# A change to a kernel

A Trainium2 kernel in raw Bass. Each change is traced through the code before it is run; then its result is given, and at the end why.

## The inputs

The reference program's inputs, by name, type and shape:

~~~text
L0_attn_x: float32 [4, 1024, 128]
L0_attn_slope_rate: float32 [8, 1, 1]
L0_attn_qkvu_w: float32 [512, 128]
L0_attn_qkvu_b: float32 [512]
L0_attn_out_w: float32 [128, 128]
L0_attn_out_b: float32 [128]
L0_attn_theta: float32 [8, 1, 16]
L0_ffn_wqkv: float32 [2, 128, 1536]
L0_ffn_q_scale: float32 [2, 64]
L0_ffn_k_scale: float32 [2, 64]
L0_ffn_wo: float32 [2, 512, 128]
L0_ffn_ln_g: float32 [2, 128]
L0_ffn_ln_b: float32 [2, 128]
L0_ffn_w1: float32 [2, 128, 682]
L0_ffn_b1: float32 [2, 682]
L0_ffn_w2: float32 [2, 341, 128]
L0_ffn_b2: float32 [2, 128]
L1_attn_wave_w: float32 [16, 128]
L1_attn_wave_b: float32 [16]
L1_attn_kernel_w: float32 [512, 128]
L1_attn_kernel_b: float32 [512]
L1_attn_out_w: float32 [128, 128]
L1_ffn_gate_w: float32 [128, 8]
L1_ffn_gate_b: float32 [8]
L1_ffn_w1: float32 [8, 128, 128]
L1_ffn_b1: float32 [8, 128]
L1_ffn_w2: float32 [8, 128, 128]
L1_ffn_b2: float32 [8, 128]
L1_ffn_w3: float32 [8, 128, 128]
L1_ffn_b3: float32 [8, 128]
~~~

## The kernel

This version passes the check below. Parts that the changes do not touch are left out, as marked.

~~~python
import math
from contextlib import ExitStack
import concourse.bass as bass
from concourse import mybir
F32 = mybir.dt.float32
BF16 = mybir.dt.bfloat16
I32 = mybir.dt.int32
U32 = mybir.dt.uint32
ALU = mybir.AluOpType
ACT = mybir.ActivationFunctionType
AXX = mybir.AxisListType.X
P = 128
B, N, D = 4, 1024, 128
T = N // P
BLK = 512
J = N // BLK
TB = BLK // P
LN_EPS = 1e-5
H, HD = 8, 16
G = 2
# ... lines 21 to 23 left out
ROUND = 12582912.0
LAYERS, HB, DH, WIN = 2, 8, 64, 64
INNER = HB * DH
PAIRS = HB // 2
# ... lines 28 to 30 left out
HALF = P // 2
MASKED = -1e30
S, KS = 33, 64
CW = 2 * H + H * S
SC = 3
NCH = S // SC
CHUNKS = T * NCH
# ... lines 38 to 43 stand in the diff
    return bass.AP(tensor=tensor_ap.tensor, offset=tensor_ap.offset, ap=[tensor_ap.ap[0]] + [list(d) for d in dims])
def plan(keys):
    where, turns, nxt = {}, {}, {}
    for key, pool in keys:
# ... lines 48 to 51 left out
        turns[bank] = turns.get(bank, 0) + 1
    return where, turns
PROJ, SCORE, TURN, CB = ("pa", "pb"), ("sc",), ("ta", "tb"), ("c0", "c1")
# ... lines 55 to 66 stand in the diff
    return norm_steps(2 + 2 * l + j) + [("ff", l, j, f) for f in range(FB)] + [("down", l, j)]
def opening_steps():
    steps = [("xT",)] + [("kq", i) for i in range(2 * J * G)] + [("vu",), ("kt",), ("KV",), ("E", 0)]
# ... lines 70 to 74 left out
def first_times(e):
    at, opening, out = AT[e], opening_steps(), []
    for i, step in enumerate(opening):
        out.append((-2.0 - OPENING * (1 - i / len(opening)) + at["opening"], step))
    for l in range(LAYERS):
        for what, phase in at.items():
            if what not in ("wo", "opening", "dense"):
                out += [(SECOND_LAYER * l + t + phase, (what, l, t)) for t in range(T)]
        for j in range(J):
            end = SECOND_LAYER * l + TB * j + TB - 1 + AT["pe"]["wo"]
# ... lines 85 to 103 stand in the diff
            if n % NCH == NCH // 2 and n // NCH + 1 < T:
                steps.append(("w", n // NCH + 1))
        if n >= LAG:
            steps.append(("acc", n - LAG))
# ... lines 108 to 114 stand in the diff
QA = QL + E_
def expert_part(q):
# ... lines 117 to 125 left out
        for lag, what in enumerate(stages):
# ... lines 127 to 129 left out
def merge(main, side):
    out, done = [], 0
    for i, step in enumerate(main):
        out.append(step)
        while done < len(side) and (done + 1) * len(main) <= (i + 1) * len(side):
            out.append(side[done])
# ... lines 136 to 151 stand in the diff
    "vu": lambda: [(("vu", p), PROJ) for p in range(T // 2)],
    "kt": lambda: [(("kt", p), TURN) for p in range(T // 2)],
    "KV": lambda: [(("KV", j), TURN) for j in range(J)],
# ... lines 155 to 160 left out
    "shift": lambda l, j: [], "rn": lambda l, t: [], "rot": lambda l, t: [], "X": lambda l, n: [],
    "proj": lambda l, t: [(("qp", l, t), PROJ), (("kp", l, t), PROJ)],
    "v": lambda l, t: [(("vp", l, t), PROJ)],
# ... lines 164 to 180 stand in the diff
MOE_KEYS = {
    "soft": lambda m: [(("pT", m), MOE_BANKS)],
# ... lines 183 to 189 left out
def second_keys():
    return [k for what, *n in SECOND for k in SECOND_KEYS[what](*n)]
def moe_keys():
# ... lines 193 to 204 stand in the diff
    cd_where, cd_turns = plan(second_keys())
    m_where, m_turns = plan(moe_keys())
    where = {**ab_where, **cd_where}
    turns = {**ab_turns, **cd_turns}
    with ExitStack() as ctx:
        def sb(name, shape, dt=F32):
            return ctx.enter_context(nc.sbuf_tensor(name, shape, dt))
        psum = {n: ctx.enter_context(nc.psum_tensor(n, [P, BLK], F32)) for n in ("pa", "pb", "ta", "tb", "c0", "c1")}
        psum["sc"] = ctx.enter_context(nc.psum_tensor("sc", [P, 2, BLK], F32))
# ... lines 214 to 217 left out
        wo = sb("wo", [P, LAYERS, 4, D])
# ... lines 219 to 226 left out
        ident = sb("ident", [P, P])
# ... lines 228 to 234 left out
        rot = sb("rot", [P, LAYERS, T, 2, 2, DH])
        cb = sb("cb", [P, CW])
        sidx = sb("sidx", [P, S])
        base = sb("base", [P, T])
# ... lines 239 to 243 left out
        def col(i, rows=P):
# ... lines 245 to 247 left out
        xm = sb("xm", [P, 1 + N])
        x2 = xm[:, 1:1 + N]
        x2tok = sb("x2tok", [P, T, D])
# ... lines 251 to 260 left out
        def part(which, *shape):
            n = 1
            for s in shape:
                n *= s
            at = used[which]
            used[which] = at + n
            v = (pool_c if which == "c" else pool_a)[:, at:at + n]
            if len(shape) == 1:
                return v
            names = " ".join(f"d{i}" for i in range(len(shape)))
            return v.rearrange(f"p ({names}) -> p {names}", **{f"d{i}": s for i, s in enumerate(shape)})
# ... lines 272 to 277 left out
        KV = part("a", T, D)
# ... lines 279 to 287 left out
        qn = part("b", 2, HB, DH)
        r2 = part("b", 2, HB, DH)
# ... lines 290 to 300 stand in the diff
        rsum = sb("rsum", [P, 2, HB])
        rinv = sb("rinv", [P, 2, HB])
        wk = part("c", T, CW)
        sgt = part("c", 2, T, H)
        fp = part("c", 4, T)
        pos = part("c", T, S)
        lo = part("c", T, S)
        tmp = pos
        frac = part("c", T * S, 2)
        idx = sb("idx", [P, T, S], U32)
# ... lines 311 to 313 left out
        cT = part("c", BLK)
# ... lines 315 to 317 left out
        x3 = x2tok
# ... lines 319 to 356 left out
        table = nc.dram_tensor("rows_of_x2", (N + 1, 2 * D), F32, kind="Internal").ap()
        x3_dram = nc.dram_tensor("x3_of_all", (B * N, D), F32, kind="Internal").ap()
        PER = {
# ... lines 360 to 369 stand in the diff
        MOE = {n: ctx.enter_context(nc.semaphore(f"d_{n}")) for n in ("x3", "max", "exp", "rank", "relu", "experts", "sum")}
        filled = {n: ctx.enter_context(nc.semaphore(f"{n}_filled")) for n in psum}
# ... lines 372 to 375 left out
        def reach(eng, sem, value):
            if not isinstance(value, int) or value > 0:
                eng.wait_ge(sem, value)
                if not isinstance(value, int) and eng in (nc.gpsimd, nc.sync):
# ... lines 380 to 385 stand in the diff
            bank, n = where[key]
            reach(eng, filled[bank], (b + (bank in CB)) * turns[bank] + n + 1)
            return psum[bank]
        def wait_drained(eng, key, b):
            bank, n = where[key]
            reach(eng, drained[bank], (b + (bank in CB)) * turns[bank] + n + 1)
        def wait_free(eng, key, b):
            bank, n = where[key]
            reach(eng, drained[bank], (b + (bank in CB)) * turns[bank] + n)
            return psum[bank]
        def full(key):
            return filled[where[key][0]]
        def empty(key):
            return drained[where[key][0]]
# ... lines 400 to 406 left out
        def moe_free(eng, *key):
            bank, n = m_where[key]
            eng.wait_ge(drained[bank], B * turns[bank] + n)
            return psum[bank]
        def moe_full(*key):
            return filled[m_where[key][0]]
# ... lines 413 to 424 stand in the diff
                if part_ == "second":
                    second(B - 1, *s)
                else:
                    moe(*s)
        def chunk_added(eng, b, n):
            if n % BCH == BCH - 1:
                wait_filled(eng, ("sum", n // BCH), b)
            else:
                wait(eng, "c_acc", b, n + 1 - n // BCH)
# ... lines 434 to 439 left out
        def _(sp):
            sp.wait_ge(setup["ready"], 1)
            def first(b, what, *a):
                if what == "xT":
                    wait_drained(sp, ("xT", J - 1), b - 1)
                    sp.dma_start(xtok[:], A["batch"](A["x"], b)).then_inc(SEM["x_loaded"], 16)
                elif what == "v":
                    l, n = a
                    wait_drained(sp, ("vp", l, n), b)
                    i = T * l + n
# ... lines 450 to 468 stand in the diff
                    wait_drained(sp, ("xT", J - 1), B - 1)
                sp.dma_start(xtok[:], A["batch"](x3_dram, m)).then_inc(MOE["x3"], 16)
            def moe(what, *a):
# ... lines 472 to 479 left out
            for dst, src in weight_loads:
                sp.dma_start(dst, src).then_inc(loaded, 16)
            run(sp, first, second, moe)
# ... lines 483 to 489 stand in the diff
            for name in sorted(AHEAD):
# ... lines 491 to 502 left out
            pool.wait_ge(setup["pool"], 1)
# ... lines 504 to 511 stand in the diff
                        gat[:, n % GB, s, :], None, table,
# ... lines 513 to 527 stand in the diff
                            ap3(frac[:, S * t:, c], [[2, S], [0, H]]), ALU.mult)
                    ins.then_inc(SEM["c_w"], 1)
# ... lines 530 to 533 left out
            def moe(what, *a):
# ... lines 535 to 537 left out
        def _(act):
# ... lines 539 to 546 left out
            def log_exp():
                nc.scalar.preload_act_table_set("natural_log_exp_and_others")
            def copy_out(key, dst, b, view=None):
                src = wait_filled(act, key, b)
                nc.scalar.copy(dst, src[:, :] if view is None else view(src)).then_inc(empty(key), 1)
            def tiles(n):
                return lambda s: s[:, :].rearrange("p (a b) -> p a b", a=n)
            def first(b, what, *a):
# ... lines 555 to 578 left out
                elif what == "mean":
                    m, = a
                    wait_drained(act, ("mean", m), b)
                    nc.scalar.activation(lnq[:, m % 2, :], lnc[:, m % 2, :], ACT.Square).then_inc(SEM["ln_square"], 1)
                elif what == "var":
                    m, = a
                    src = wait_filled(act, ("var", m), b)
                    nc.scalar.activation(lnq[:, m % 2, :], src[:, :], ACT.Ln, bias=col(EPS)).then_inc(empty(("var", m)), 1)
# ... lines 587 to 593 stand in the diff
                    i = T * l + n
# ... lines 595 to 613 left out
                elif what == "X":
# ... lines 615 to 621 left out
                    ins.then_inc(empty(("S", l, n)), 1)
                elif what == "P":
                    l, n = a
# ... lines 625 to 634 stand in the diff
                    src = wait_filled(act, key, b)
                    if f == 2:
                        wait_drained(act, ("up", l, j, 0), b)
                    nc.scalar.activation(gel(l, j, f)[0:w], src[0:w, :], ACT.Gelu, bias=col(BG + FB * l + f, w)).then_inc(empty(key), 1)
                    if f == FB - 1:
                        log_exp()
# ... lines 641 to 655 stand in the diff
                    j, = a
                    src = wait_filled(act, ("co", j), b)
                    nc.scalar.activation(zc[:], src[:, :].rearrange("p (a b) -> p a b", a=TB), ACT.Silu).then_inc(empty(("co", j)), 1)
                    log_exp()
                    token_rstd(SEM["c_rstd"], lambda: wait(act, "c_bn", b, T * (j + 1)), lambda: wait(act, "c_rstd", b, 2 * j + 1), TB * j)
            def moe(what, *a):
# ... lines 662 to 711 left out
        def _(dve):
# ... lines 713 to 732 left out
            def shift(dst, src, j, sem):
                V.tensor_copy(dst[0:64], src[0:64, 1 + BLK * j:1 + BLK * (j + 1)]).then_inc(SEM[sem], 1)
                V.tensor_copy(dst[64:P], src[64:P, BLK * j:BLK * (j + 1)]).then_inc(SEM[sem], 1)
# ... lines 736 to 744 left out
            def first(b, what, *a):
# ... lines 746 to 784 left out
                elif what == "y":
# ... lines 786 to 788 left out
                    V.tensor_scalar(ms, ss1[:, 0, :], 1.0 / D, RMS_EPS, ALU.mult, ALU.add).then_inc(SEM["a_newton"], 1)
                    wait(dve, "a_newton", b, 1)
                    polish(ss1[:, 2, :], ms, newt[:, 0:T], SEM["a_newton"], lambda k: wait(dve, "a_newton", b, 1 + k))
                    for t in range(T):
                        ins = V.scalar_tensor_tensor(y[:, t, :], att[:, t // TB, P * (t % TB):P * (t % TB + 1)], ss1[:, 2, t:t + 1],
# ... lines 794 to 799 left out
                elif what == "mean":
                    m, = a
                    src = block_of(x1 if m < 2 else xb, m % 2)
                    if 2 <= m < 6:
                        l, j = divmod(m - 2, 2)
                        wait_drained(dve, ("wo", l, j), b)
# ... lines 806 to 813 stand in the diff
                    mean = wait_filled(dve, ("mean", m), b)
# ... lines 815 to 826 stand in the diff
                    if l == 0:
                        wait(dve, "ln_out", b, j + 1)
# ... lines 829 to 842 left out
                elif what == "S":
                    l, n = a
                    sc = wait_filled(dve, ("S", l, n), b)
                    V.tensor_reduce(nmax[:, n % 2], sc[:, :, :].rearrange("p e (r k) -> p e r k", r=PAIRS), AXX, ALU.max,
                                    negate=True).then_inc(SEM["b_max"], 1)
                elif what == "R":
                    l, n = a
                    wait_drained(dve, ("S", l, n), b)
# ... lines 851 to 862 stand in the diff
                    V.tensor_tensor(block_of(xm, j), src[:, :], block_of((x1, xb)[l], j), ALU.add).then_inc(empty(("wo", l, j)), 1)
# ... lines 864 to 878 left out
                        V.tensor_tensor(dst, dst, block_of(x1, j), ALU.add).then_inc(SEM["f_res"], 1)
# ... lines 880 to 887 left out
            def rotate(b, l, t):
                i = T * l + t
                wait_drained(dve, ("kp", l, t), b)
                for s in range(2):
                    at, o = 32 * s, 32 * (1 - s)
# ... lines 893 to 901 left out
            def token_polish(at, sem, done):
                ts = slice(at, at + TB)
                V.tensor_scalar(rst[:, 0, ts], mv[:, ts, 1], LN_EPS, None, ALU.add).then_inc(sem, 1)
                done(1)
                polish(rst[:, 1, ts], rst[:, 0, ts], newt[:, 0:TB], sem, lambda k: done(1 + k))
# ... lines 907 to 916 stand in the diff
                    if c == 0:
                        wait(dve, "c_w", b, t + 1)
                    wait(dve, f"c_gather{n % GB}", b, 16 * SC * (n // GB + 1))
                    g4 = gat[:, n % GB].rearrange("p s (c h d) -> p (s c) h d", c=2, h=H)
                    wv = ap3(wlh[:, t % 2, SC * c, 0, :], [[H, 2 * SC], [1, H], [0, HD]])
                    V.tensor_tensor(g4, g4, wv, ALU.mult).then_inc(SEM["c_prod"], 1)
                elif what == "co":
                    j, = a
                    wait_drained(dve, ("co", j), b)
                    V.tensor_tensor(zc[:], zc[:], x2tok[:, TB * j:TB * (j + 1), :], ALU.add).then_inc(SEM["c_z"], 1)
                    wait(dve, "c_z", b, j + 1)
                    for t in range(TB * j, TB * (j + 1)):
                        V.bn_stats(bn[:, t, :], zc[:, t % TB, :]).then_inc(SEM["c_bn"], 1)
                    wait(dve, "c_bn", b, T * j + TB)
                    apart(dve)
                    for t in range(TB * j, TB * (j + 1)):
# ... lines 933 to 940 stand in the diff
                if what == "soft":
                    m, = a
                    moe_drained(dve, "lg", m, J - 1)
                    V.tensor_reduce(lgs[:, m, 0:1], lgS(m), AXX, ALU.max, negate=True).then_inc(MOE["max"], 1)
# ... lines 945 to 952 left out
                elif what == "y":
                    q, = a
# ... lines 955 to 978 stand in the diff
                moe_drained(dve, "pT", m)
                def step(i, ins):
                    ins.then_inc(MOE["rank"], 1)
                    dve.wait_ge(MOE["rank"], 7 * m + i)
# ... lines 983 to 1018 left out
        def _(pe):
# ... lines 1020 to 1023 left out
            PE = nc.tensor
            mm = PE.matmul
            def turn_tiles(out, src, n=TB):
                for i in range(n):
                    ins = PE.transpose(out[:, P * i:P * (i + 1)], src(i), ident[:])
                return ins
            def first(b, what, *a):
# ... lines 1031 to 1105 left out
                elif what == "mean":
                    m, = a
                    src = block_of(x1 if m < 2 else xb, m % 2)
                    if m < 2:
# ... lines 1110 to 1116 stand in the diff
                    out = wait_free(pe, ("mean", m), b)
# ... lines 1118 to 1124 stand in the diff
                    l, n = a
                    wait(pe, "b_shift", b, 4 * l + 2 * (n // TB) + 2)
# ... lines 1127 to 1138 left out
                elif what == "P":
                    l, n = a
                    wait_drained(pe, ("S", l, n), b)
# ... lines 1142 to 1156 stand in the diff
                    apart(pe)
                    wait(pe, f"b_mix{n % 2}", b, 32 * ((T * l + n) // 2 + 1))
                    out = wait_free(pe, ("O", l, n), b)
                    for pr in range(PAIRS):
# ... lines 1161 to 1172 stand in the diff
                    ins.then_inc(full(("wo", l, n)), 1)
                elif what == "ff":
# ... lines 1175 to 1194 left out
            def scores(b, l, t):
# ... lines 1196 to 1199 left out
                for pr in range(PAIRS):
                    for half in range(2):
                        first_, second_ = t % 2, (t - 1 + half) % 2
                        for e in range(2):
                            rows = slice(DH * e, DH * (e + 1))
                            keys = ap3(keyT[rows, 0, first_, pr, :], [[(2 + second_ - first_) * PAIRS * HALF, 2], [1, HALF]])
                            ins = mm(out[HALF * half:HALF * (half + 1), e, P * pr:P * (pr + 1)], qTs[rows, t % 2, pr, HALF * half:HALF * (half + 1)],
                                     keys, start=False, stop=(pr == PAIRS - 1), skip_group_check=True)
                ins.then_inc(full(("S", l, t)), 1)
# ... lines 1209 to 1215 stand in the diff
                    t, = a
                    out = wait_free(pe, ("wk", t), b)
                    mm(out[:, 0:CW], x2[:, P * t:P * (t + 1)], wc[:], start=True, stop=True).then_inc(full(("wk", t)), 1)
# ... lines 1219 to 1239 left out
            def moe(what, *a):
# ... lines 1241 to 1331 left out
def kernel(**inputs):
# ... lines 1333 to 1337 left out
    rows = np.array([(4 * g + r) * HD + d for g in range(G) for r in range(4) for _ in range(2) for d in range(HD)])
# ... lines 1339 to 1375 left out
    turn = (np.arange(DH) + DH // 2) % DH
    host["qkscale"] = c(np.stack([np.stack([qs, ks], 1), np.stack([qs[:, turn], ks[:, turn]], 1)], 1).reshape(LAYERS * 256))
    f4 = np.float32
# ... lines 1379 to 1391 left out
    half, i, k = np.arange(P)[:, None] // WIN, np.arange(P)[:, None] % WIN, np.arange(P)[None]
# ... lines 1393 to 1405 left out
    arrays, dram = {}, {}
    for name, a in host.items():
        arrays[f"in_{name}"] = a
        dram[name] = nc.dram_tensor(f"in_{name}", a.shape, mybir.dt.from_np(a.dtype), kind="ExternalInput").ap()
# ... lines 1410 to 1412 left out
    def loads(v):
        full = lambda n: (v[n][:], dram[n])
        out_ = [full(n) for n in ("ident", "cols", "kqb", "wkq", "wvu", "slope_c", "blockd", "ow1", "wqkv", "wo", "w1", "w2", "wc", "ow2",
                                  "gw", "gb", "band", "base")]
# ... lines 1417 to 1422 stand in the diff
        return out_
    def batch_of(t, b):
        rows_ = t[b * N:(b + 1) * N] if isinstance(b, int) else t[bass.ds(b * N, N)]
        return rows_.rearrange("(t p) d -> p t d", p=P)
    A = {"x": dram["x"].rearrange("b n d -> (b n) d"), "loads": loads, "batch": batch_of, "flat": lambda t: t,
# ... lines 1428 to 1433 left out
~~~

## The check

Each version is built for the chip and then run in the instruction-level simulator with its race detector on. The run must end, and the outputs must be finite and agree with the reference within bounds. A version can fail by a data race, a semaphore race, a deadlock, NaN or inf, wrong values, a read of memory that it has not written, or a refusal by the build. The simulator fills memory that was never written with NaN and refuses most reads of bytes that still belong to an earlier tile. The race detector takes semaphore waits and drains, with what follows from them, as order. Queue order serves between TensorE's matmuls and transposes, except in the row-tile case below; on another engine it does not order a compute instruction's write after an earlier compute instruction's read, whatever the distance. It also counts as data races, when nothing orders them, two engines on one PSUM bank and 32-partition quadrant, reads included; two matmuls from different row tiles of one tiling mode into one bank and quadrant; and two Pool instructions in which different Q7 cores both read or both write the same 16 partitions, the cores being counted from each operand's start partition. A wait on an engine's compute instruction covers its earlier compute instructions. Most reads of SBUF or PSUM bytes last written under another tensor's name are refused, padding included.

## Change 1, to the kernel above

~~~diff
--- before.py
+++ after.py
@@ -38,6 +38,8 @@
 BCH = TB * NCH
 GB = 5
 LAG = 2
+AHEAD_CHUNKS = 12
+HALF_TABLE = 2 * NCH - 1
 E_ = 8
 EARLY = B - 1
 def ap3(tensor_ap, dims):
@@ -55,12 +57,15 @@
 OPENING = 6.0
 SECOND_LAYER = 9.0
 AT = {
-    "pe": {"proj": -2.0, "S": 0.1, "O": 1.45, "wo": 1.48, "turn": -0.5, "v": -0.3, "P": 0.8, "R": 0.9, "opening": 0.0, "dense": 0.0},
-    "act": {"proj": -2.0, "rn": -1.8, "X": 0.3, "turn": -0.5, "v": -0.3, "P": 0.8, "R": 0.9, "opening": 0.0, "dense": 0.0},
-    "dve": {"proj": -2.0, "S": 0.1, "rn": -1.8, "O": 1.45, "wo": 1.48, "rot": -1.4, "R": 0.9, "opening": 0.0, "dense": 0.0},
+    "pe": {"proj": -2.0, "S": 0.1, "O": 1.45, "wo": 1.83, "turn": -0.5, "v": -0.3, "P": 0.8, "oT": 1.75, "opening": 0.0, "dense": 0.0},
+    "act": {"proj": -2.0, "rn": -1.8, "X": 0.3, "turn": -0.5, "v": -0.3, "P": 0.8, "oT": 1.75, "opening": 0.0, "dense": 0.0},
+    "dve": {"proj": -2.0, "S": 0.1, "rn": -1.8, "O": 1.45, "wo": 1.83, "rot": -1.4, "R": 0.9, "opening": 0.0, "dense": 0.0},
 }
 DENSE = (0.5, 0.65, 0.8)
-HEAD_AT, GATHER_AT, GATHER_END = -8.0, -6.0, 19.5
+HEAD_AT, GATHER_AT, GATHER_END = -8.0, -5.0, 15.0
+NEXT_AT, NEXT_GATHER, NEXT_END = 17.3, 18.8, 21.3
+SUM_LAG = 0.4
+NORMS = (0, 1, 2, 3, 4, 6, 5, 7)
 def norm_steps(m):
     return [("mean", m), ("var", m)]
 def feed_forward_steps(l, j):
@@ -85,19 +90,42 @@
             if e != "act":
                 out.append((end - AT["pe"]["wo"] + at["wo"], ("wo", l, j)))
             steps = feed_forward_steps(l, j)
-            if l == LAYERS - 1 and j == J - 1:
-                steps[3:3] = [("mean", 6)]
-                steps[5:5] = [("var", 6)]
-                steps += norm_steps(7)
+            if l == LAYERS - 1:
+                steps += norm_steps(6 + j)
             for k, step in enumerate(steps):
                 out.append((math.ceil(end) + k // len(DENSE) + DENSE[k % len(DENSE)] + at["dense"], step))
             if l == 0:
                 out.append((out[-1][0] + 0.1, ("shift", 1, j)))
+    out += next_times(SECOND, {"acc": SUM_LAG})
     return sorted(out, key=lambda x: x[0])
+def next_times(steps, lag):
+    out = []
+    for i, (what, *a) in enumerate(steps[:HEAD]):
+        out.append((NEXT_AT + (NEXT_GATHER - NEXT_AT) * i / HEAD, (what, *a)))
+    for what, *a in steps[HEAD:]:
+        if what in ("g", "w", "acc") and when(what, *a) < AHEAD_CHUNKS:
+            out.append((NEXT_GATHER + (NEXT_END - NEXT_GATHER) * when(what, *a) / AHEAD_CHUNKS + lag.get(what, 0), (what, *a)))
+    return out
+def late_times(steps, lag):
+    out = []
+    late = second_head(1)
+    for i, (what, *a) in enumerate(late):
+        out.append((HEAD_AT + (GATHER_AT - HEAD_AT) * i / len(late), (what, *a)))
+    for what, *a in steps[HEAD:]:
+        if what not in ("x2t", "wk", "pos") and when(what, *a) >= AHEAD_CHUNKS:
+            n = when(what, *a) - AHEAD_CHUNKS
+            out.append((GATHER_AT + (GATHER_END - GATHER_AT) * n / (CHUNKS - AHEAD_CHUNKS) + lag.get(what, 0), (what, *a)))
+    return out
+def when(what, *a):
+    if what == "w":
+        return NCH * (a[0] - 1) + NCH // 2
+    return BCH * (a[0] + 1) - 1 if what in ("cT", "co") else a[0]
 def first_steps(e):
     return [step for _, step in first_times(e)]
+def second_head(j):
+    return [("x2t", j)] + [("wk", t) for t in range(TB * j, TB * (j + 1))] + [("pos", j)]
 def second_steps():
-    steps = [("x2t", j) for j in range(J)] + [("wk", t) for t in range(T)] + [("pos",), ("w", 0)]
+    steps = second_head(0) + [("w", 0)]
     for n in range(CHUNKS + LAG):
         if n < CHUNKS:
             steps.append(("g", n))
@@ -108,7 +136,10 @@
             if (n - LAG + 1) % BCH == 0:
                 j = (n - LAG) // BCH
                 steps += [("cT", j), ("co", j)]
+        if n == HALF_TABLE - GB:
+            steps += second_head(1)
     return steps
+HEAD = 2 + TB + 1
 CLEAR = 12
 QE = E_ * EARLY * J
 QL = QE + E_
@@ -136,16 +167,18 @@
             done += 1
     return out + side[done:]
 def tail_steps():
-    second = [("second", *x) for x in SECOND]
+    done = {step for _, step in next_times(SECOND, {})}
+    late = second_head(1)
+    second = [("second", *x) for x in late + [x for x in SECOND if x not in done and x not in late]]
     beside = [s for m in range(EARLY) for s in gating_steps(m)] + moe_steps(0, QE, ("h1", "h2", "y", "vs"))
     beside += [("x3T", EARLY, 0), ("lg", EARLY, 0)] + moe_steps(QE, QL, ("h1", "h2", "y"))
     last = moe_steps(QL, QA, ("h1", "h2", "y"))
     behind = [("x3T", EARLY, 1), ("lg", EARLY, 1)] + last[:3] + [("soft", EARLY), ("rank", EARLY)] + last[3:]
     behind += [("vs", q) for q in range(QE, QA)] + [("iT", EARLY)]
     k = len(second) - CLEAR
-    return second[:HEAD] + merge(second[HEAD:k], [("moe", *x) for x in beside]) + second[k:] + [("moe", *x) for x in behind]
-FIRST, SECOND = {e: first_steps(e) for e in AT}, second_steps()
-HEAD = 2 + T + 2
+    return second[:len(late)] + merge(second[len(late):k], [("moe", *x) for x in beside]) + second[k:] + [("moe", *x) for x in behind]
+SECOND = second_steps()
+FIRST = {e: first_steps(e) for e in AT}
 FIRST_KEYS = {
     "xT": lambda: [(("xT", j), PROJ) for j in range(J)],
     "kq": lambda i: [(("kq", i), PROJ)],
@@ -164,17 +197,23 @@
     "turn": lambda l, t: [(("qT", l, t), TURN), (("kT", l, t), TURN)],
     "S": lambda l, t: [(("S", l, t), SCORE)],
     "P": lambda l, t: [(("PT", l, t, i), TURN) for i in range(2)],
-    "R": lambda l, t: [(("rb", l, t), TURN)],
+    "R": lambda l, t: [],
+    "oT": lambda l, t: [(("oT", l, t), TURN)],
     "O": lambda l, t: [(("O", l, t), TURN)],
     "wo": lambda l, j: [(("wo", l, j), PROJ)],
     "ff": lambda l, j, f: [(("gate", l, j, f), PROJ), (("up", l, j, f), PROJ)],
     "down": lambda l, j: [(("down", l, j), PROJ)],
+    "x2t": lambda j: [(("x2t", j), PROJ)],
+    "wk": lambda t: [(("wk", t), PROJ)],
+    "pos": lambda j: [], "w": lambda t: [], "g": lambda n: [], "acc": lambda n: [],
 }
+AHEAD_STEPS = ("x2t", "wk", "pos", "w", "g", "acc")
 SECOND_KEYS = {
-    "pos": lambda: [], "w": lambda t: [], "g": lambda n: [], "cT": lambda j: [],
+    "x2t": lambda j: [(("x2t", j), ("c1",))] if j else [],
+    "wk": lambda t: [(("wk", t), ("c1",))] if t >= TB else [],
+    "pos": lambda j: [], "w": lambda t: [], "g": lambda n: [], "cT": lambda j: [],
     "acc": lambda n: [(("sum", n // BCH), ("c0",))] if n % BCH == 0 else [],
     "co": lambda j: [(("co", j), ("c1",))],
-    **{k: (lambda k: lambda i: [((k, i), CB)])(k) for k in ("x2t", "wk")},
 }
 MOE_BANKS = ("pa", "pb", "ta", "tb")
 FINAL = ("c0", "c1", "pa", "pb", "ta", "tb", "c0", "c1")
@@ -193,12 +232,8 @@
     return [k for part_, what, *n in tail_steps() if part_ == "moe" for k in MOE_KEYS[what](*n)]
 def both_steps(e):
     out = [(time, ("first", *step)) for time, step in first_times(e)]
-    for i, step in enumerate(SECOND):
-        if i < HEAD:
-            time = HEAD_AT + (GATHER_AT - HEAD_AT) * i / HEAD
-        else:
-            time = GATHER_AT + (GATHER_END - GATHER_AT) * (i - HEAD) / (len(SECOND) - HEAD)
-        out.append((time, ("second", *step)))
+    lag = {"acc": SUM_LAG, "cT": SUM_LAG + 0.05, "co": SUM_LAG + 0.1}
+    out += [(time, ("second", *step)) for time, step in late_times(SECOND, lag)]
     return [step for _, step in sorted(out, key=lambda x: x[0])]
 def build(nc, A):
     ab_where, ab_turns = plan(first_keys())
@@ -290,11 +325,12 @@
         qk = part("b", 2, INNER)
         qTs = part("b", 2, PAIRS, P)
         PT = part("b", 2, PAIRS, 2, P)
-        rb = part("b", INNER)
+        otok = part("b", INNER)
         oT = part("b", 4, BLK)
         h2 = part("b", BLK)
         hn = h2
         up = sb("up", [P, FB, BLK])
+        edge = sb("edge", [P, 1])
         ssq = sb("ssq", [P, 2, 2, 16])
         newt = sb("newt", [P, 16])
         nmax = sb("nmax", [P, 2, 2, PAIRS])
@@ -360,10 +396,10 @@
             "x_loaded": 16, "a_rot": 8, "a_scan": 16, "a_state": 2, "a_square": 8, "a_rstd": 2,
             "ln_square": 8, "ln_rstd": 8, "ln_out": 8,
             "b_shift": 8, "b_square": 32, "b_ss": 32, "b_rn": 32, "b_cos": 16, "b_sin": 32, "b_qk": 16,
-            "b_max": 16, "b_recip": 16, "b_mix0": 256, "b_mix1": 256, "b_newton": 48, "a_newton": 4, "c_newton": 8, "f_shift": 8, "f_hn": 4, "f_res": 2,
-            "c_silu": 1, "c_act": 2, "c_pos": 13, "c_w": T, "c_table": 64, "c_prod": CHUNKS, "c_acc": CHUNKS - J,
+            "b_max": 16, "b_recip": 16, "b_mix0": 256, "b_mix1": 256, "b_newton": 48, "a_newton": 4, "c_newton": 8, "f_shift": 9, "f_edge": 1, "f_hn": 4, "f_res": 2,
+            "c_silu": 2, "c_act": 4, "c_pos": 26, "c_w": T, "c_table0": 48, "c_table1": 48, "c_prod": CHUNKS, "c_acc": CHUNKS - J,
             **{f"c_gather{i}": 16 * SC * -(-(CHUNKS - i) // GB) for i in range(GB)},
-            "c_z": 2, "c_bn": 16, "c_rstd": 4, "c_x3": 8, "c_saved": 16,
+            "c_z": 2, "c_bn": 16, "c_rstd": 4, "c_x3": 8, "c_saved0": 16, "c_saved1": 16,
         }
         AHEAD = {n for n in PER if n[:2] == "c_" and not n.startswith("c_gather")}
         SEM = {n: ctx.enter_context(nc.semaphore(n)) for n in PER}
@@ -380,6 +416,8 @@
                     apart(eng)
         def apart(eng):
             eng.nop(nofuse=True)
+        def nth(m):
+            return NORMS.index(m)
         def wait(eng, name, b, n):
             reach(eng, SEM[name], (b + (name in AHEAD)) * PER[name] + n)
         def wait_filled(eng, key, b):
@@ -413,12 +451,14 @@
         def moe_empty(*key):
             return drained[m_where[key][0]]
         def run(eng, first, second, moe, order="pe"):
+            def first_or_ahead(b, what, *a):
+                (second if what in AHEAD_STEPS else first)(b, what, *a)
             for s in FIRST[order]:
-                first(0, *s)
+                first_or_ahead(0, *s)
             with eng.Fori(1, B) as b:
                 for part_, *s in both_steps(order):
                     if part_ == "first":
-                        first(b, *s)
+                        first_or_ahead(b, *s)
                     else:
                         second(b - 1, *s)
             for part_, *s in tail_steps():
@@ -450,19 +490,25 @@
                     for rows, at in ((slice(0, HALF), i % 3), (slice(HALF, P), (i + 1) % 3)):
                         sp.dma_start(vmix[rows, at], vring[rows, n % 2]).then_inc(SEM[f"b_mix{n % 2}"], 16)
             def second(b, what, *a):
-                if what == "x2t" and a[0] == J - 1:
-                    wait_drained(sp, ("x2t", J - 1), b)
+                if what == "x2t":
+                    j, = a
+                    wait_drained(sp, ("x2t", j), b)
                     wait(sp, "c_prod", b, 0)
+                    landed, half = SEM[f"c_table{j}"], x2tok[:, TB * j:TB * (j + 1), :]
                     rows = table[:, D:2 * D]
-                    sp.dma_start(table[1:N + 1, 0:D].rearrange("(t p) d -> p t d", p=P), x2tok[:]).then_inc(SEM["c_table"], 16)
-                    sp.dma_start(rows[0:N].rearrange("(t p) d -> p t d", p=P), x2tok[:]).then_inc(SEM["c_table"], 16)
-                    sp.dma_start(table[0:1, 0:D], x2tok[0:1, 0, :]).then_inc(SEM["c_table"], 16)
-                    sp.dma_start(rows[N:N + 1], x2tok[P - 1:P, T - 1, :]).then_inc(SEM["c_table"], 16)
-                elif what == "co" and a[0] == J - 1:
-                    wait(sp, "c_x3", b, T)
-                    sp.dma_start(A["batch"](A["flat"](x3_dram), b), x3[:]).then_inc(SEM["c_saved"], 16)
+                    sp.dma_start(table[1 + BLK * j:1 + BLK * (j + 1), 0:D].rearrange("(t p) d -> p t d", p=P), half).then_inc(landed, 16)
+                    sp.dma_start(rows[BLK * j:BLK * (j + 1)].rearrange("(t p) d -> p t d", p=P), half).then_inc(landed, 16)
+                    if j == 0:
+                        sp.dma_start(table[0:1, 0:D], x2tok[0:1, 0, :]).then_inc(landed, 16)
+                    else:
+                        sp.dma_start(rows[N:N + 1], x2tok[P - 1:P, T - 1, :]).then_inc(landed, 16)
+                elif what == "co":
+                    j, = a
+                    wait(sp, "c_x3", b, TB * (j + 1))
+                    sp.dma_start(A["batch"](A["flat"](x3_dram), b)[:, TB * j:TB * (j + 1), :], x3[:, TB * j:TB * (j + 1), :]).then_inc(SEM[f"c_saved{j}"], 16)
             def load_x3(m):
-                sp.wait_ge(SEM["c_saved"], 16 * (m + 2))
+                for j in range(J):
+                    sp.wait_ge(SEM[f"c_saved{j}"], 16 * (m + 2))
                 if m:
                     moe_filled(sp, "x3T", m - 1, J - 1)
                 else:
@@ -483,7 +529,8 @@
             for i in range(B * J):
                 sp.wait_ge(last["out_v" if i % 2 else "out_a"], TB * (i // 2 + 1))
                 sp.dma_start(A["outv"](i), fin[:, TB * i:TB * (i + 1), :]).then_inc(last["stored"], 16)
-            sp.wait_ge(SEM["c_saved"], 16 * (B + 1))
+            for j in range(J):
+                sp.wait_ge(SEM[f"c_saved{j}"], 16 * (B + 1))
             sp.wait_ge(last["stored"], 16 * B * J)
         @block.gpsimd
         def _(pool):
@@ -504,8 +551,16 @@
             def first(b, what, *a):
                 pass
             def gather(b, n):
+                if n == 0:
+                    wait(pool, "c_table0", b, 48)
+                if n % BCH == 0:
+                    wait(pool, "c_pos", b, 13 * (n // BCH + 1))
+                if n == HALF_TABLE:
+                    wait(pool, "c_table1", b, 48)
                 if n >= GB:
                     chunk_added(pool, b, n - GB)
+                else:
+                    chunk_added(pool, b - 1, CHUNKS - 1 - (CHUNKS - 1 - n) % GB)
                 t, c = divmod(n, NCH)
                 for s in range(SC):
                     pool.indirect_dma_start(
@@ -513,15 +568,13 @@
                         bass.IndirectOffsetOnAxis(ap=idx[:, t, SC * c + s:SC * c + s + 1], axis=0),
                     ).then_inc(SEM[f"c_gather{n % GB}"], 16)
             def second(b, what, *a):
-                if what == "pos":
-                    wait(pool, "c_pos", b, 13)
-                    wait(pool, "c_table", b, 64)
+                if what == "pos" and a[0] == 0:
                     for n in range(GB - 1):
                         gather(b, n)
                 elif what == "w":
                     t, = a
-                    if t >= 2:
-                        wait(pool, "c_prod", b, NCH * (t - 1))
+                    wait(pool, "c_pos", b, 13 * (t // TB + 1))
+                    wait(pool, "c_prod", b - (t < 2), NCH * (t - 1 + (T if t < 2 else 0)))
                     for c in range(2):
                         ins = nc.gpsimd.tensor_tensor(
                             wlh[:, t % 2, :, c, :], ap3(wk[:, t, 2 * H:], [[1, S], [S, H]]),
@@ -587,7 +640,7 @@
                     wait_drained(act, ("var", m), b)
                     nc.scalar.activation(lnq[:, m % 2, :], lnq[:, m % 2, :], ACT.Exp, scale=-0.5).then_inc(SEM["ln_rstd"], 1)
                     if 2 <= m < 6:
-                        wait(act, "ln_out", b, m + 1)
+                        wait(act, "ln_out", b, nth(m) + 1)
                         nc.scalar.activation(hn[:, :], lnc[:, m % 2, :], ACT.Identity, bias=col(LB + m // 2 - 1)).then_inc(SEM["f_hn"], 1)
                 elif what == "proj":
                     l, n = a
@@ -625,10 +678,11 @@
                     for i in range(2):
                         copy_out(("PT", l, n, i), PT[:, n % 2, 2 * i:2 * i + 2], b,
                                  lambda s: s[:, :].rearrange("p (a e c) -> p a e c", a=2, e=2))
-                elif what == "R":
-                    l, n = a
-                    wait_drained(act, ("O", *divmod((T * l + n - 1) % (LAYERS * T), T)), b - (l + n == 0))
-                    copy_out(("rb", l, n), rb[:], b)
+                elif what == "oT":
+                    l, n = a
+                    if n % TB == 0 and l + n:
+                        wait_filled(act, ("wo", *divmod((T * l + n) // TB - 1, J)), b)
+                    copy_out(("oT", l, n), oT[:, :, P * (n % TB):P * (n % TB + 1)], b, tiles(PAIRS))
                 elif what == "ff":
                     l, j, f = a
                     w, key = FW[f], ("gate", l, j, f)
@@ -641,15 +695,18 @@
             def second(b, what, *a):
                 if what == "x2t":
                     j, = a
-                    if j == 0:
-                        wait(act, "c_saved", b, 0)
+                    wait(act, f"c_saved{j}", b, 0)
                     copy_out(("x2t", j), x2tok[:, TB * j:TB * (j + 1), :], b, tiles(TB))
                 elif what == "pos":
-                    wait_drained(act, ("wk", T - 1), b)
-                    nc.scalar.activation(wk[:], wk[:], ACT.Silu).then_inc(SEM["c_silu"], 1)
-                    wait(act, "c_silu", b, 1)
-                    nc.scalar.activation(sgt[:, 0], wk[:, :, 0:H], ACT.Sigmoid).then_inc(SEM["c_act"], 1)
-                    nc.scalar.activation(sgt[:, 1], wk[:, :, H:2 * H], ACT.Tanh).then_inc(SEM["c_act"], 1)
+                    j, = a
+                    ts = slice(TB * j, TB * (j + 1))
+                    wait_drained(act, ("wk", TB * (j + 1) - 1), b)
+                    wait(act, "c_pos", b - 1, 13 * (j + 1))
+                    nc.scalar.activation(wk[:, ts], wk[:, ts], ACT.Silu).then_inc(SEM["c_silu"], 1)
+                    wait(act, "c_silu", b, j + 1)
+                    nc.scalar.activation(sgt[:, 0, ts], wk[:, ts, 0:H], ACT.Sigmoid).then_inc(SEM["c_act"], 1)
+                    nc.scalar.activation(sgt[:, 1, ts], wk[:, ts, H:2 * H], ACT.Tanh).then_inc(SEM["c_act"], 1)
+                    log_exp()
                 elif what == "cT":
                     copy_out(("sum", a[0]), cT[:, :], b)
                 elif what == "co":
@@ -806,8 +863,14 @@
                         if m > 2:
                             pl, pj = divmod(m - 3, 2)
                             wait_drained(dve, ("up", pl, pj, FB - 1), b)
-                        shift(h2, xm, j, "f_shift")
-                        wait(dve, "f_shift", b, 2 * (m - 2) + 2)
+                        if m < 5:
+                            shift(h2, xm, j, "f_shift")
+                        else:
+                            V.tensor_copy(h2[0:64], xm[0:64, 1 + BLK:1 + N]).then_inc(SEM["f_shift"], 1)
+                            V.tensor_copy(h2[64:P, 1:BLK], xm[64:P, 1 + BLK:N]).then_inc(SEM["f_shift"], 1)
+                            wait(dve, "f_edge", b, 1)
+                            V.tensor_copy(h2[64:P, 0:1], edge[64:P]).then_inc(SEM["f_shift"], 1)
+                        wait(dve, "f_shift", b, 2 * (m - 2) + 2 + (m == 5))
                         src = h2[:, :]
                     elif m >= 6:
                         wait(dve, "f_res", b, m - 5)
@@ -815,12 +878,15 @@
                     V.tensor_tensor(lnc[:, m % 2, :], src, mean[:, :], ALU.subtract).then_inc(empty(("mean", m)), 1)
                 elif what == "var":
                     m, = a
-                    wait(dve, "ln_rstd", b, m + 1)
+                    wait(dve, "ln_rstd", b, nth(m) + 1)
                     if m < 2:
                         V.tensor_tensor(block_of(x1, m), lnc[:, m % 2, :], lnq[:, m % 2, :], ALU.mult).then_inc(SEM["ln_out"], 1)
                     elif m < 6:
                         V.scalar_tensor_tensor(lnc[:, m % 2, :], lnc[:, m % 2, :], col(LG + m // 2 - 1), lnq[:, m % 2, :], ALU.mult, ALU.mult).then_inc(SEM["ln_out"], 1)
                     else:
+                        if m == 6:
+                            V.tensor_copy(edge[64:P], xm[64:P, BLK:BLK + 1]).then_inc(SEM["f_edge"], 1)
+                            wait(dve, "f_edge", b, 1)
                         V.tensor_tensor(x2[:, BLK * (m - 6):BLK * (m - 5)], lnc[:, m % 2, :], lnq[:, m % 2, :], ALU.mult).then_inc(SEM["ln_out"], 1)
                 elif what == "shift":
                     l, j = a
@@ -851,12 +917,12 @@
                     V.reciprocal(rinv[:, n % 2], rsum[:, n % 2]).then_inc(SEM["b_recip"], 1)
                 elif what == "O":
                     l, n = a
-                    if n % TB == 0 and l + n:
-                        wait_filled(dve, ("wo", *divmod((T * l + n) // TB - 1, J)), b)
-                    wait_drained(dve, ("rb", l, n), b)
+                    if l + n:
+                        wait_filled(dve, ("oT", *divmod(T * l + n - 1, T)), b)
+                    wait(dve, "b_recip", b, T * l + n + 1)
                     src = wait_filled(dve, ("O", l, n), b)
-                    V.tensor_tensor(oT[:, :, P * (n % TB):P * (n % TB + 1)], src[:, :].rearrange("p (a c) -> p a c", a=PAIRS),
-                                    rb.rearrange("p (a c) -> p a c", a=PAIRS), ALU.mult).then_inc(empty(("O", l, n)), 1)
+                    V.tensor_tensor(otok.rearrange("p (h d) -> p h d", h=HB), src[:, :].rearrange("p (h d) -> p h d", h=HB),
+                                    ap3(rinv[:, n % 2, :], [[1, HB], [0, DH]]), ALU.mult).then_inc(empty(("O", l, n)), 1)
                 elif what == "wo":
                     l, j = a
                     src = wait_filled(dve, ("wo", l, j), b)
@@ -907,10 +973,11 @@
             def second(b, what, *a):
                 if what == "wk":
                     t, = a
+                    wait(dve, "c_w", b - 1, t + 1)
                     src = wait_filled(dve, ("wk", t), b)
                     V.tensor_tensor(wk[:, t, :], src[:, 0:CW], cb[:], ALU.add).then_inc(empty(("wk", t)), 1)
                 elif what == "pos":
-                    positions(b)
+                    positions(b, *a)
                 elif what == "g":
                     n, = a
                     t, c = divmod(n, NCH)
@@ -933,8 +1000,7 @@
                         V.bn_aggr(mv[:, t, :], bn[:, t, :]).then_inc(SEM["c_bn"], 1)
                     wait(dve, "c_rstd", b, 2 * j + 2)
                     token_polish(TB * j, SEM["c_newton"], lambda k: wait(dve, "c_newton", b, 4 * j + k))
-                    if j == 0:
-                        wait(dve, "c_table", b, 64)
+                    wait(dve, f"c_table{j}", b, 48)
                     for t in range(TB * j, TB * (j + 1)):
                         V.tensor_scalar(x3[:, t, :], zc[:, t % TB, :], mv[:, t, 0:1], rst[:, 1, t:t + 1], ALU.subtract, ALU.mult).then_inc(SEM["c_x3"], 1)
             def moe(what, *a):
@@ -955,24 +1021,30 @@
                     src = moe_filled(dve, "y", q)
                     V.tensor_tensor(ys(q).rearrange("p (t c) -> p t c", t=TB), src[:, :].rearrange("p (t c) -> p t c", t=TB),
                                     ap3(mw[:, expert_part(q)[0], 3, :], [[0, TB], [1, D]]), ALU.add).then_inc(moe_empty("y", q), 1)
-            def positions(b):
-                wait(dve, "c_act", b, 2)
+            def positions(b, j):
+                ts = slice(TB * j, TB * (j + 1))
+                p4, l4, f4 = pos[:, ts], lo[:, ts], frac.rearrange("p (t s) c -> p t s c", t=T)[:, ts]
+                wait(dve, "c_act", b, 2 * (j + 1))
+                wait(dve, "c_w", b - 1, TB * (j + 1))
                 def step(i, ins):
                     ins.then_inc(SEM["c_pos"], 1)
-                    wait(dve, "c_pos", b, i)
-                step(1, V.tensor_reduce(fp[:, 0, :], sgt[:, 0], AXX, ALU.add))
-                step(2, V.tensor_reduce(fp[:, 1, :], sgt[:, 1], AXX, ALU.add))
-                step(3, V.tensor_scalar(fp[:, 2, :], fp[:, 0, :], 15.0 / H, 1.0, ALU.mult, ALU.add))
-                step(4, V.scalar_tensor_tensor(fp[:, 3, :], fp[:, 1, :], 16.0 / H, base[:], ALU.mult, ALU.add))
-                step(5, V.tensor_tensor(pos, ap3(sidx[:], [[0, T], [1, S]]), ap3(fp[:, 2, :], [[1, T], [0, S]]), ALU.mult))
-                step(6, V.tensor_tensor(pos, pos, ap3(fp[:, 3, :], [[1, T], [0, S]]), ALU.add))
-                step(7, V.tensor_scalar(pos, pos, 0.0, N - 1.0, ALU.max, ALU.min))
-                step(8, V.tensor_scalar(lo, pos, ROUND, ROUND, ALU.add, ALU.subtract))
-                step(9, V.tensor_tensor(frac[:, :, 0].rearrange("p (t s) -> p t s", t=T), lo, pos, ALU.is_gt))
-                step(10, V.tensor_tensor(lo, lo, frac[:, :, 0].rearrange("p (t s) -> p t s", t=T), ALU.subtract))
-                step(11, V.tensor_tensor(frac[:, :, 1].rearrange("p (t s) -> p t s", t=T), pos, lo, ALU.subtract))
-                step(12, V.tensor_scalar(frac[:, :, 0], frac[:, :, 1], -1.0, 1.0, ALU.mult, ALU.add))
-                V.tensor_scalar(idx[:], lo, 1.0, None, ALU.add).then_inc(SEM["c_pos"], 1)
+                    wait(dve, "c_pos", b, 13 * j + i)
+                def spread(k):
+                    return ap3(fp[:, k, ts], [[1, TB], [0, S]])
+                step(1, V.tensor_reduce(fp[:, 0, ts], sgt[:, 0, ts], AXX, ALU.add))
+                step(2, V.tensor_reduce(fp[:, 1, ts], sgt[:, 1, ts], AXX, ALU.add))
+                step(3, V.tensor_scalar(fp[:, 2, ts], fp[:, 0, ts], 15.0 / H, 1.0, ALU.mult, ALU.add))
+                step(4, V.scalar_tensor_tensor(fp[:, 3, ts], fp[:, 1, ts], 16.0 / H, base[:, ts], ALU.mult, ALU.add))
+                step(5, V.tensor_tensor(p4, ap3(sidx[:], [[0, TB], [1, S]]), spread(2), ALU.mult))
+                step(6, V.tensor_tensor(p4, p4, spread(3), ALU.add))
+                step(7, V.tensor_scalar(p4, p4, 0.0, N - 1.0, ALU.max, ALU.min))
+                step(8, V.tensor_scalar(l4, p4, ROUND, ROUND, ALU.add, ALU.subtract))
+                step(9, V.tensor_tensor(f4[:, :, :, 0], l4, p4, ALU.is_gt))
+                step(10, V.tensor_tensor(l4, l4, f4[:, :, :, 0], ALU.subtract))
+                step(11, V.tensor_tensor(f4[:, :, :, 1], p4, l4, ALU.subtract))
+                step(12, V.tensor_scalar(f4[:, :, :, 0], f4[:, :, :, 1], -1.0, 1.0, ALU.mult, ALU.add))
+                wait(dve, f"c_gather{(BCH * (j + 1) - 1) % GB}", b - 1, 16 * SC * ((BCH * (j + 1) - 1) // GB + 1))
+                V.tensor_scalar(idx[:, ts], l4, 1.0, None, ALU.add).then_inc(SEM["c_pos"], 1)
             def ranks(m):
                 other = ap3(prT[:, m], [[E_, T], [0, E_], [1, E_]])
                 own = ap3(prT[:, m], [[E_, T], [1, E_], [0, E_]])
@@ -1110,7 +1182,7 @@
                         wait_drained(pe, ("ao", m), b)
                         apart(pe)
                     elif m < 6:
-                        wait(pe, "f_shift", b, 2 * (m - 2) + 2)
+                        wait(pe, "f_shift", b, 2 * (m - 2) + 2 + (m == 5))
                         src = h2[:, :]
                     else:
                         wait(pe, "f_res", b, m - 5)
@@ -1118,7 +1190,7 @@
                     mm(out[:, :], meanw[:], src, start=True, stop=True).then_inc(full(("mean", m)), 1)
                 elif what == "var":
                     m, = a
-                    wait(pe, "ln_square", b, m + 1)
+                    wait(pe, "ln_square", b, nth(m) + 1)
                     out = wait_free(pe, ("var", m), b)
                     mm(out[:, :], meanw[:], lnq[:, m % 2, :], start=True, stop=True).then_inc(full(("var", m)), 1)
                 elif what in ("proj", "v"):
@@ -1142,15 +1214,11 @@
                     for i in range(2):
                         out = wait_free(pe, ("PT", l, n, i), b)
                         turn_tiles(out, lambda k: prob[:, n % 2, 2 * i + k // 2, k % 2, :]).then_inc(full(("PT", l, n, i)), 1)
-                elif what == "R":
-                    l, n = a
-                    wait(pe, "b_recip", b, T * l + n + 1)
-                    out = wait_free(pe, ("rb", l, n), b)
-                    for h in range(HB):
-                        e, c = h % 2, P * (h // 2)
-                        ins = mm(out[DH * e:DH * (e + 1), c:c + P], ap3(rinv[:, n % 2, h:h + 1], [[0, DH]]), ident[:], start=True, stop=True,
-                                 skip_group_check=True)
-                    ins.then_inc(full(("rb", l, n)), 1)
+                elif what == "oT":
+                    l, n = a
+                    wait_drained(pe, ("O", l, n), b)
+                    out = wait_free(pe, ("oT", l, n), b)
+                    turn_tiles(out, lambda i: otok[:, P * i:P * (i + 1)], PAIRS).then_inc(full(("oT", l, n)), 1)
                 elif what == "O":
                     l, n = a
                     wait_drained(pe, ("PT", l, n, 1), b)
@@ -1161,12 +1229,12 @@
                         for half, v in ((0, vmix[:, (T * l + n) % 3]), (1, vring[:, n % 2])):
                             q = slice(HALF * half, HALF * (half + 1))
                             for e in range(2):
-                                ins = mm(out[DH * e:DH * (e + 1), P * pr + HALF * half:P * pr + HALF * (half + 1)], v[:, 2 * pr + e, :],
-                                         PT[:, n % 2, pr, e, q], start=True, stop=True, skip_group_check=True)
+                                ins = mm(out[q, DH * (2 * pr + e):DH * (2 * pr + e + 1)], PT[:, n % 2, pr, e, q], v[:, 2 * pr + e, :],
+                                         start=True, stop=True, skip_group_check=True)
                     ins.then_inc(full(("O", l, n)), 1)
                 elif what == "wo":
                     l, n = a
-                    wait_drained(pe, ("O", l, TB * n + TB - 1), b)
+                    wait_drained(pe, ("oT", l, TB * n + TB - 1), b)
                     out = wait_free(pe, ("wo", l, n), b)
                     for i in range(4):
                         ins = mm(out[:, :], wo[:, l, i, :], oT[:, i, :], start=(i == 0), stop=(i == 3))
@@ -1209,7 +1277,7 @@
             def second(b, what, *a):
                 if what == "x2t":
                     j, = a
-                    wait(pe, "ln_out", b, 7 + j)
+                    wait(pe, "ln_out", b, nth(6 + j) + 1)
                     out = wait_free(pe, ("x2t", j), b)
                     turn_tiles(out, lambda i: x2[:, BLK * j + P * i:BLK * j + P * (i + 1)]).then_inc(full(("x2t", j)), 1)
                 elif what == "wk":
@@ -1417,6 +1485,8 @@
         out_ += [(v["rbase"], dram["rbase"]), (v["tri"], dram["tri"])]
         for n in ("vub", "cb", "slope", "sidx"):
             out_.append((v[n][:], everywhere(dram[n], dram[n].shape[0])))
+        for at in (0, D):
+            out_.append((v["table"][BLK:N + 1, at:at + D], dram["x"][0, 0:N + 1 - BLK]))
         out_.append((v["posr"], everywhere(dram["posr"], N)))
         out_.append((v["qkscale"].rearrange("p l c -> p (l c)"), everywhere(dram["qkscale"], LAYERS * 256)))
         out_.append((v["ties"][:].rearrange("p a b -> p (a b)"), everywhere(dram["ties"], E_ * E_)))
~~~

### Trace

1. Hunks in order.
 - Constants AHEAD_CHUNKS=12, HALF_TABLE=21.
 - AT: `wo` moves to 1.83, `oT` is new at 1.75, `R` stays on DVE only.
 - NORMS order; norm 6 comes before norm 5.
 - `next_times`, `late_times`, `when`, `second_head`: batch b's head 0 and chunks 0..11 join the first part.
 - Tail list and HEAD=7.
 - PSUM keys: x2t 0 and wk 0..3 go to pa/pb, x2t 1 and wk 4..7 to c1, sums to c0.
 - `otok` replaces `rb`; `edge` is added.
 - PER: f_shift 9, f_edge 1, c_silu 2, c_act 4, c_pos 26, c_table0/1 48, c_saved0/1 16.
 - `nth`; `run` dispatch; SP table and save halves; Pool gather and w waits.
 - ACT oT/pos; DVE mean/var/O/wk/co/positions; PE O/oT/waits.
 - Loads now seed table rows 512..1024.

2. Step lists. SECOND starts x2t 0, wk 0..3, pos 0, w 0: seven entries, HEAD=7. `when("w",1)`=5 and `when("w",2)`=16, so w 1 is ahead and w 2 late. Chunks 0..11 are ahead, 12..87 late. head(1) is issued first in `late_times` and in the tail; the tail drops `done` and `late`. Each step appears once per batch. On c1 the order is x2t 1, wk 4..7, co 0, co 1, in both the plan and the issue.

3. Norm order. Layer 1 j=0: end=9+3+1.83=13.83, so mean 4 is at 14.5 and, with eight steps, mean 6 at 16.5 and var 6 at 16.65. j=1: end 17.83, mean 5 at 18.5, mean 7 at 20.5. The order 0,1,2,3,4,6,5,7 matches NORMS. PE, ACT and DVE wait `nth(m) + 1`; x2t 0 waits ln_out 6, x2t 1 waits 8. x2t 0 is at 17.3, after 16.65. lnc slot 0 passes from m=4 to m=6: mean 6 waits f_res 1, which follows down and hence hn. Slot 1 passes 3, 5, 7, and ACT has waited ln_out before each reuse.

4. Does var 6 destroy a column that norm 5 needs? The old shift j=1 reads `xm[64:P, 512:1024]`; column 512 is x2 column 511, in block 0. `V.tensor_copy(edge[64:P], xm[64:P, BLK:BLK+1])` saves it, and `wait(dve, "f_edge", b, 1)` stands before the overwrite. At m=5, h2 columns 1..511 take 513..1023 and column 0 takes edge. f_shift gives 2,4,6,9; both waiters use 2*3+2+1=9. In and out both start at partition 64. Closed.

5. Attention output. lhsT is PT[128, 64 queries], rhs is v[128, 64], output `out[q, DH*(2pr+e)...]`. K is 128 for all, so there are no distinct row tiles. Each matmul has start=True and stop=True and no sum is open, so clearing bits costs nothing. The old R had h=2*(c/P)+e, so rinv's head order matches. The transpose of otok tile i gives rows e*64+d, what oT pair i held before.

6. Reuse there. otok: DVE waits oT(n-1) filled; for l+n=0 its wait on O filled covers PE's earlier transpose. oT: ACT at n%4=0 waits the earlier `wo` filled; at the batch start oT filled covers PE's wo(1,1). rinv slot n%2: R n follows O(n-1), which waited oT(n-2), which waited O(n-2) drained. At the batch turn, R(0,1) comes after O(0,0) at 1.45, whose filled wait covers oT(1,7). rsum: part of X is left out, but its score maximum is made by DVE after R(n-2). TURN order on PE and ACT agrees (turn 1.5, oT 1.75, next P 1.8). `shift` of layer 1 falls at 6.9, before proj at 7.0.

7. Gather ring. g 11 leads to gather 15 if the omitted line issues n+GB-1. Gather 0 waits chunk 87-(87%5)=85, slot 0; gather 2 waits chunk 87 through sum filled; gather 4 waits 84. At b=0 the values are at most 86 for c_acc and 2 for c0, which an initial credit must give; the crediting lines are left out in part. wlh: w 0 waits c_prod 77 of b-1, w 1 waits 88, w 2 waits 11. Each covers the last reader of its slot.

8. Halved positions. c_pos is 13 per half, 26 in all; w waits 13*(t//4+1). DVE waits c_w of b-1 before wk, frac and pos are rewritten; ACT waits c_pos of b-1 before sgt. idx: the j=0 write waits slot 3 at 9*48 of the previous batch, j=1 slot 2 at 18*48 = its PER, so 0 at the first trip. The other slots were waited for in DVE's own g steps. Chunks 12..15 in flight read idx of t=1, disjoint from the j=1 write. AP shapes are [P,4,33] from step 5 of `positions` on.

9. Table halves. Each half posts three DMAs, 48. Row spans 1..512 and 513..1024, and 0..511 and 512..1024, are disjoint. Can a gather before 21 need half 1? Slope is at most 16, shift at most 16, if sidx runs -16..16: tile 1 chunk 9 gives 255+13*16+16=479, idx 480. Chunk 10 may reach 527, and it is n=21, which waits c_table1. Tile 0 ends at 399. Rows 0..511 are rewritten for the next batch only after `wait(sp, "c_prod", b, 0)`, all 88 products.

10. The operand of each gather is nevertheless the whole `table`. The seeding of `table[BLK:N + 1]` (513 rows from 513 rows of x, both halves) makes every byte written before gather 0. SP's write of half 1 has no order against gathers 12..20. By rows touched there is no overlap; if the race detector takes the whole operand, it is a race. The Trainium skill does not say how indices are counted, so this stays open.

11. x2tok: ACT waits c_saved{j}; co waits c_table{j} 48 before x3 overwrites it; SP saves each half after c_x3 4 and 8. load_x3 waits 16*(m+2) on both, the initial 16 included. x2 block 0 is overwritten by wo(0,0), whose filled wait covers PE's wk 3. SP blocks on co 0 near 3.7, whose suppliers all lie earlier in every list; no cycle shows.

12. Weighing: counts, ring reuse, norm order and head layout all close. The riskiest new access is the early gather beside SP's write of half 1, closed by row by `if n == HALF_TABLE:` with its c_table1 wait, and open only if operands are counted whole. The forecast is a pass, with a data race as the main alternative.

Verdict before the run: it passes the check (chance of passing: 66 in 100).

### Result

The version passed the check.

## Why change 1 passed

A near version deadlocked:

~~~text
DeadlockException: Deadlock detected!
simulate(): machine quiescent with 13 timeline(s) still parked — deadlock:
  Core 0: PE waits for DVE, DVE waits for ACT, ACT waits for PE.
  The program has branches, so an instruction said to be still to come may never run.
  Core 0: PE is stuck at I-9685 (EventSemaphore, just before kernel.py:1100): ln_out (Sem108) is 5 and must be >= 6. DVE I-5626 (TensorTensor, kernel.py:890) would add 1, but comes 1 instruction after I-5624, where DVE is stuck; 10 more instructions would add to it.
[cut]
~~~

From that version to this one:

~~~diff
--- before.py
+++ after.py
@@ -64,5 +64,5 @@
 DENSE = (0.5, 0.65, 0.8)
 HEAD_AT, GATHER_AT, GATHER_END = -8.0, -5.0, 15.0
-NEXT_AT, NEXT_GATHER, NEXT_END = 16.5, 18.0, 20.5
+NEXT_AT, NEXT_GATHER, NEXT_END = 17.3, 18.8, 21.3
 SUM_LAG = 0.4
 NORMS = (0, 1, 2, 3, 4, 6, 5, 7)
@@ -1486,4 +1486,6 @@
         for n in ("vub", "cb", "slope", "sidx"):
             out_.append((v[n][:], everywhere(dram[n], dram[n].shape[0])))
+        for at in (0, D):
+            out_.append((v["table"][BLK:N + 1, at:at + D], dram["x"][0, 0:N + 1 - BLK]))
         out_.append((v["posr"], everywhere(dram["posr"], N)))
         out_.append((v["qkscale"].rearrange("p l c -> p (l c)"), everywhere(dram["qkscale"], LAYERS * 256)))
~~~

The easiest place to break is the step order shared by all engines. `x2t` 0 on PE waits `nth(6 + j) + 1`, so ln_out 6, and only the normalisation half of `var` 6 makes that increment. The dense steps of layer 1, block 0 put `mean` 6 at 16.5 and `var` 6 at 16.65. `NEXT_AT` = 17.3 places `x2t` 0 after both, so PE has already issued the `var` 6 matmul when it blocks.

The near version had `NEXT_AT` = 16.5. The sort goes by time alone and `next_times` is appended last, so the order became `mean` 6, `x2t` 0 (16.5), `var` 6. PE stood at ln_out >= 6 with the value 5, left by norms 0 to 4. DVE needs ACT's ln_rstd of `var` 6. ACT follows the same order, so it stands at its own `x2t` 0 first, where `copy_out` waits for PE's transpose, and that transpose and the `var` 6 matmul both lie behind PE's own wait. This is the printed cycle of PE, DVE and ACT; that PE and ACT are stuck in `x2t` 0 and DVE in `var` 6 is read from the code, the times and the count. The deciding rule comes from code and message: on one in-order queue, a wait must follow every instruction on that queue that its increment depends on.

The added seeding of `table` rows 512 to 1024 gives those rows a written value before the early gathers. The deadlock does not test it; no run of the new times without it is shown.

On a chip. No chip run of this version is shown, and a pass in the simulator leaves that open.

The trace in hindsight. The forecast was right. Step 3 decided it: it computed `mean` 6 at 16.5, `var` 6 at 16.65, `x2t` 0 at 17.3 and the ln_out value 6, all of which recount correctly. 

Step 12 ranked the early gather above this order, though the near run failed on the order. The pass settles step 10's doubt for this checker: the gathers beside SP's write of half 1 were not reported. It does not show how the detector counts the operand. Step 3's eight dense steps rest on the unprinted `FB`; step 7 rests on unprinted initial credits and the unprinted gather call, step 6 partly on the unprinted rest of `X`, and step 9 on an assumed `sidx` and `base`.

To carry over. When steps are placed by time constants in one list that several in-order engines follow, compute the time of each moved step and of every step that feeds its wait, ties included, and check that the feeding steps come first on the waiting engine's own queue.
